# A change to a kernel

A Trainium2 kernel in raw Bass. Each change is traced through the code before it is run; then its result is given, and at the end why.

## The inputs

From the reference program:

~~~python
kernel_name = 'mk_decoder_postln_d2_seqx_r2_49fa31'
~~~

The reference program's inputs, by name, type and shape:

~~~text
x: float32 [2, 2048, 512]
ctx_1024: float32 [2, 77, 512]
L0_attn_A: float32 [512, 16, 16]
L0_attn_Bp: float32 [512, 16]
L0_attn_Cp: float32 [512, 16]
L0_attn_Dp: float32 [512]
L0_attn_Wg: float32 [512, 512]
L0_attn_bg: float32 [512]
L0_attn_gamma: float32 [512]
L0_attn_beta: float32 [512]
L0_xattn_Wk: float32 [512, 512]
L0_xattn_Wv: float32 [512, 512]
L0_xattn_bv: float32 [512]
L0_xattn_Wq: float32 [512, 512]
L0_xattn_bq: float32 [512]
L0_xattn_Wo: float32 [512, 512]
L0_xattn_bo: float32 [512]
L0_ffn_w_gate: float32 [1536, 512]
L0_ffn_w_up: float32 [1536, 512]
L0_ffn_w_down: float32 [512, 1536]
L1_attn_in_proj_w: float32 [2048, 512]
L1_attn_conv_w: float32 [1024, 1, 4]
L1_attn_conv_b: float32 [1024]
L1_attn_x_proj_w: float32 [33, 1024]
L1_attn_dt_proj_w: float32 [1024, 1]
L1_attn_dt_proj_b: float32 [1024]
L1_attn_A_log: float32 [16]
L1_attn_D: float32 [1024]
L1_attn_out_proj_w: float32 [512, 1024]
L1_attn_ln_g: float32 [1024]
L1_attn_ln_b: float32 [1024]
L1_xattn_Wq: float32 [512, 512]
L1_xattn_bq: float32 [512]
L1_xattn_Wk: float32 [512, 512]
L1_xattn_bk: float32 [512]
L1_xattn_Wv: float32 [512, 512]
L1_xattn_bv: float32 [512]
L1_xattn_Wo: float32 [512, 512]
L1_xattn_bo: float32 [512]
L1_ffn_rhs: float32 [512, 512]
~~~

## The kernel

This version passes the check below. Parts that the changes do not touch are left out, as marked.

~~~python
from contextlib import ExitStack
import numpy as np
import concourse.bass as bass
from concourse import mybir
ALU = mybir.AluOpType
ACT = mybir.ActivationFunctionType
AX = mybir.AxisListType
F32 = mybir.dt.float32
BF16 = mybir.dt.bfloat16
I16 = mybir.dt.int16
B, L, D = 2, 2048, 512
T = B * L
P = 128
KD = D // P
# ... lines 15 to 21 left out
GB = 4
# ... lines 23 to 25 left out
MAGIC = 12582912.0
# ... lines 27 to 34 left out
        for i, sem in enumerate(self.sems):
# ... lines 36 to 41 left out
    def sb(self, name, shape, dt=F32):
        return self.ctx.enter_context(self.nc.sbuf_tensor(f"{self.stage}_{name}", shape, dt))
    def ps(self, name, shape, dt=F32):
        return self.ctx.enter_context(self.nc.psum_tensor(f"{self.stage}_{name}", shape, dt))
    def sem(self, name, free=0):
        self.sems.append(self.nc.alloc_semaphore(name=f"{self.stage}_{name}"))
        if free:
            self.free[self.sems[-1].name] = free
        return self.sems[-1]
# ... lines 51 to 55 left out
def front_stage(nc, x_t, wg_t, bg, xgp, ac_pk, b_pk, dp_pk, e0, mask, ident, keep, hp_d, ctx_t, cw, ffn_w, ffn_t):
# ... lines 57 to 67 left out
    with ExitStack() as ctx:
        s = Scope(nc, ctx, "gp")
        msk, idn = s.sb("msk", [P, P]), s.sb("idn", [P, P])
# ... lines 71 to 74 left out
        w, bias = s.sb("w", [P, KD, D]), s.sb("bias", [P, KD])
# ... lines 76 to 99 left out
        mm, gated, prod, stored = s.sem("mm"), s.sem("gated"), s.sem("prod"), s.sem("stored")
# ... lines 101 to 440 left out
def ssm_stage(nc, xgp, keep, hp_d, mask, ygp):
# ... lines 442 to 446 left out
    with ExitStack() as ctx:
# ... lines 448 to 456 left out
        rg = s.sb("rg", [P, 2, GB, P])
        S = s.sb("S", [P, 2, GB, CW])
# ... lines 459 to 463 left out
        stored, bex, b0x, bdx, tbx, obx, rgd, vmm, sev, kmm, kad, ymm, yev = [
# ... lines 465 to 612 left out
NU = 4
# ... lines 614 to 616 left out
        self.st = s.sb(name + "_st", [P, NU, parts, 6])
        self.mv = s.sb(name + "_mv", [P, NU, 2])
        self.sd = s.sb(name + "_sd", [P, NU])
        self.rs = s.sb(name + "_rs", [P, NU])
        self.stats, self.seen, self.aggr, self.root, self.rstd = [
            s.sem(f"{name}_{n}") for n in ("stats", "seen", "aggr", "root", "rstd")]
# ... lines 623 to 635 left out
def attn0_stage(nc, ygp, x_d, gamma, beta, bo, ident, keep, x2_d, amax_d):
    SC = float(D) ** -0.5
    NB = T // P // NU
# ... lines 639 to 642 left out
    with ExitStack() as ctx:
        s = Scope(nc, ctx, "at0")
        idn = s.sb("idn", [P, P])
        gm, bt = s.sb("gm", [P, D]), s.sb("bt", [P, D])
        one = s.sb("one", [1, P])
        eps = s.sb("eps", [P, 1])
# ... lines 649 to 658 left out
        st, mv = s.sb("st", [P, 3, NU, 6]), s.sb("mv", [P, 3, NU, 2])
        sd, rs, mr = s.sb("sd", [P, 3, NU]), s.sb("rs", [P, 3, NU]), s.sb("mr", [P, 3, NU])
        yps = s.ps("yps", [P, NU, D])
        big = s.ps("big", [P, 2, D])
        sps = s.ps("sps", [P, D])
        pps = s.ps("pps", [P, NU, P])
        cst, set_, out, stored, amf = s.sem("cst"), s.sem("set"), s.sem("out"), s.sem("stored"), s.sem("amf")
        yin, xin = [s.sem("yin0"), s.sem("yin1")], [s.sem("xin0"), s.sem("xin1")]
        ytr, aok, agm, abt, sums, x1ok, xtr, xte = [s.sem(n) for n in ("ytr", "aok", "agm", "abt", "sums", "x1ok", "xtr", "xte")]
        sc, mxo, nmo, ex, rpo, prn, ptr, pte, vo, res, x2ok, amo = [s.sem(n) for n in (
            "sc", "mxo", "nmo", "ex", "rpo", "prn", "ptr", "pte", "vo", "res", "x2ok", "amo")]
        stats, aggr, root, rstd, mrs = [s.sem(n) for n in ("stats", "aggr", "root", "rstd", "mrs")]
# ... lines 671 to 881 left out
        self.col, self.red, self.chain, self.ok = [s.sem(f"{name}_{n}") for n in ("col", "red", "chain", "ok")]
# ... lines 883 to 905 left out
def ffn_stage(nc, R, downT, ffn_t, ident, x2_d, amx_d, up_d, gate_d, g2_d, x3_d):
    NB = T // TB
    NG = NB * HB_
    NO, NZ, NC_ = 6, 3, 6
# ... lines 910 to 912 left out
    with ExitStack() as ctx:
        s = Scope(nc, ctx, "ff")
        idn = s.sb("idn", [P, P])
        scx = s.sb("scx", [P, 10])
        xs, gs, us, s2, os_ = [Scale(s, n, (scx[:, 2 * i:2 * i + 1], scx[:, 2 * i + 1:2 * i + 2])) for i, n in enumerate(("xs", "gs", "us", "s2", "os"))]
# ... lines 918 to 921 left out
        magic, eps = s.sb("magic", [P, 1]), s.sb("eps", [P, 1])
# ... lines 923 to 938 left out
        d1, d2, d3, dpr, r1, r2, dmm, res, rin, yok, yst = [s.sem(n) for n in ("d1", "d2", "d3", "dpr", "r1", "r2", "dmm", "res", "rin", "yok", "yst")]
        st = [s.sem(f"st{n}") for n in range(NO)]
# ... lines 941 to 1231 left out
        def _(dve):
# ... lines 1233 to 1302 left out
            def product(n, p=None):
# ... lines 1304 to 1307 left out
                nc.vector.scalar_tensor_tensor(out=o_, in0=o_, scalar=MAGIC, in1=gq, op0=ALU.subtract, op1=ALU.mult).then_inc(dpr, 1)
            def round_o(n, p=None):
# ... lines 1310 to 1312 left out
                nc.vector.tensor_scalar(o_, o_, os_.mul, MAGIC, ALU.mult, ALU.add).then_inc(r1, 1)
                dve.wait_ge(r1, 1 + k)
                nc.vector.tensor_scalar(o_, o_, MAGIC, None, ALU.subtract).then_inc(r2, 1)
            def finish(n):
                v = n % 2
                dve.wait_ge(rin, 1 + n * 16 + 16)
                for u in range(NU):
                    dve.wait_ge(dmm, 1 + n * NU + u + 1)
                    nc.vector.scalar_tensor_tensor(out=x[:, u], in0=ps[:, v * NU + u], scalar=os_.s, in1=x[:, u], op0=ALU.mult, op1=ALU.add).then_inc(res, 1)
                for u in range(NU):
                    dve.wait_ge(res, 1 + n * NU + u + 1)
                    nc.vector.bn_stats(nn.st[:, u, 0], x[:, u]).then_inc(nn.stats, 1)
# ... lines 1325 to 1337 left out
            dve.wait_ge(os_.ok, 2)
# ... lines 1339 to 1360 left out
def inner_stage(nc, x3_d, ident, win_t, conv_w, conv_b, xp_t, dtw, dtb, a_log, sel_b, keepA, flag, u_d, dt_d, w_d, xd_d, xt_d):
    NB = T // TB
    with ExitStack() as ctx:
        s = Scope(nc, ctx, "in")
        idn = s.sb("idn", [P, P])
# ... lines 1366 to 1412 left out
        def _(sp):
            sp.dma_start(idn[:], ident).then_inc(idl, 16)
# ... lines 1415 to 1454 left out
        def _(pe):
# ... lines 1456 to 1500 left out
            nc.tensor.transpose(ps[0:3, 0, 0:P], q3[:], idn[:]).then_inc(bt, 1)
# ... lines 1502 to 1504 left out
            nc.tensor.transpose(ps[0:1, 0, 0:P], vm[:], idn[:]).then_inc(bt, 1)
        @block.scalar
        def _(act):
            def copy_xt(n):
                act.wait_ge(xts, 1 + n * 16)
                for k in range(KD):
                    r = n * RG + k
                    act.wait_ge(rmm, 1 + r + 1)
                    nc.scalar.copy(xt[:, k], ps[:, r % 2]).then_inc(rev, 1)
            def copy_xi(n, c):
# ... lines 1515 to 1519 left out
                nc.scalar.copy(xi[:, n % 2, c, 3:], ps[:, r % 2]).then_inc(rev, 1)
            def copy_halo(n):
                act.wait_ge(rev, 1 + n * RG)
                act.wait_ge(cv, 1 + (n - 1) * CB)
                nc.scalar.copy(xi[:, n % 2, :, 0:3], xi[:, (n - 1) % 2, :, TB:TB + 3]).then_inc(halo, 1)
            def copy_xd(m):
# ... lines 1526 to 1529 left out
                nc.scalar.copy(xd[:], px[0:NX]).then_inc(xde, 1)
            def exps(m, cs):
                act.wait_ge(pdm, 1 + m + 1)
                for c in cs:
                    act.wait_ge(pt1, 1 + max(m - 1, 0) * CB + (c + 1 if m else 0))
                    nc.scalar.activation(E[:, c], px[:], ACT.Abs, scale=wd[:, c:c + 1], bias=bd[:, c:c + 1]).then_inc(ab, 1)
                for c in cs:
                    act.wait_ge(wst[m % 2][c], 1 + m // 2 * 16)
                    nc.scalar.activation(V[:, m % 2, c], px[:], ACT.Relu, scale=wd[:, c:c + 1], bias=bd[:, c:c + 1]).then_inc(rl, 1)
# ... lines 1539 to 1541 left out
            def logs(m, cs):
                for c in cs:
# ... lines 1544 to 1546 left out
                    nc.scalar.activation(lb[:, i % LB], Wm[:, m % 2, c], ACT.Ln, bias=1.0).then_inc(ln, 1)
# ... lines 1548 to 1556 left out
            for n in range(NB + 2):
# ... lines 1558 to 1584 left out
                if n == NB:
# ... lines 1586 to 1588 left out
                    nc.scalar.activation(vb[:, 1], eb[:], ACT.Ln, bias=1.0).then_inc(bl, 1)
        @block.gpsimd
        def _(pool):
            nc.gpsimd.memset(one[:], 1.0).then_inc(ones, 1)
            nc.gpsimd.memset(q3[:], -3.0e38).then_inc(bq, 1)
            def one_plus(m, c):
# ... lines 1595 to 1597 left out
                nc.gpsimd.tensor_scalar(Wm[:, m % 2, c], E[:, c], 1.0, 1.0, ALU.mult, ALU.add).then_inc(p1, 1)
            def less_one(m, c):
                pool.wait_ge(*after(m, c, p1, p1v))
                nc.gpsimd.tensor_scalar(Wm[:, m % 2, c], Wm[:, m % 2, c], 1.0, -1.0, ALU.mult, ALU.add).then_inc(w1, 1)
            def lost(m, c):
                pool.wait_ge(*after(m, c, w1, w1v))
                nc.gpsimd.tensor_tensor(E[:, c], E[:, c], Wm[:, m % 2, c], ALU.subtract).then_inc(r0, 1)
            def relu_plus(m, c):
                pool.wait_ge(*after(m, c, r0, r0v))
                pool.wait_ge(rl, 1 + m * CB + c + 1)
                nc.gpsimd.tensor_tensor(V[:, m % 2, c], V[:, m % 2, c], E[:, c], ALU.add).then_inc(pt1, 1)
# ... lines 1609 to 1630 left out
        def _(dve):
# ... lines 1632 to 1637 left out
            nc.vector.tensor_reduce(slow[:], keepA[:], AX.X, ALU.max).then_inc(nok, 1)
            nc.vector.tensor_reduce(fast[:], keepA[:], AX.X, ALU.min).then_inc(nok, 1)
            def conv(n, c):
# ... lines 1641 to 1645 left out
                nc.vector.tensor_scalar(a, xi[:, n % 2, c, 3:], cw[:, c, 3:4], cb[:, c:c + 1], ALU.mult, ALU.add).then_inc(cvc, 1)
# ... lines 1647 to 1653 left out
            def extremes(m):
                dve.wait_ge(xde, 1 + m + 1)
                nc.vector.tensor_reduce(xmx[:, m:m + 1], xd[:], AX.X, ALU.max).then_inc(xr_, 1)
                nc.vector.tensor_reduce(xmn[:, m:m + 1], xd[:], AX.X, ALU.min).then_inc(xr_, 1)
            def largest_u(m, h):
                cs = slice(h * (CB // 2), (h + 1) * (CB // 2))
                dve.wait_ge(uok, 1 + m * CB + CB)
                nc.vector.tensor_reduce(mxu[:, m, cs], u[:, m % 2, cs], AX.X, ALU.max, apply_absolute_value=True).then_inc(umd, 1)
            def dts(m, cs):
                for c in cs:
# ... lines 1664 to 1666 left out
                    nc.vector.tensor_tensor(lb[:, i % LB], lb[:, i % LB], V[:, m % 2, c], ALU.add).then_inc(ds, 1)
# ... lines 1668 to 1671 left out
            def gather_bounds():
# ... lines 1673 to 1675 left out
                nc.vector.tensor_reduce(q3[0:1, 0:1], xmx[0:1], AX.X, ALU.max).then_inc(bq, 1)
                nc.vector.tensor_scalar(xmn[:], xmn[:], -1.0, None, ALU.mult).then_inc(bv, 1)
                dve.wait_ge(bv, 2)
                nc.vector.tensor_reduce(q3[0:1, 1:2], xmn[0:1], AX.X, ALU.max).then_inc(bq, 1)
                nc.vector.tensor_tensor(xmx[:], xmx[:], xmn[:], ALU.max).then_inc(bv, 1)
                nc.vector.tensor_reduce(um[:], mxu[:].rearrange("p n c -> p c n"), AX.X, ALU.max).then_inc(bv, 1)
# ... lines 1682 to 1684 left out
                nc.vector.tensor_reduce(q3[0:NX, 2:3], xmx[:], AX.X, ALU.max).then_inc(bq, 1)
            def spread_bounds():
                dve.wait_ge(bt, 2)
                nc.vector.tensor_reduce(q1[:], ps[0:3, 0, 0:P], AX.X, ALU.max).then_inc(bd1, 1)
                dve.wait_ge(bd1, 2)
                nc.vector.tensor_scalar(dg[:], idn[0:3, 0:3], q1[:, 0:1], None, ALU.mult).then_inc(bd1, 1)
            def bounds_of_dt():
# ... lines 1692 to 1700 left out
                nc.vector.reciprocal(slow[:], slow[:]).then_inc(nok, 1)
                dve.wait_ge(ak, 6)
                nc.vector.tensor_tensor(vb[:, 0], vb[:, 0], bd[:], ALU.add).then_inc(ak, 1)
                dve.wait_ge(ak, 7)
                nc.vector.tensor_scalar(vb[:, 0], vb[:, 0], 40.0, None, ALU.min).then_inc(bv, 1)
            def bounds():
# ... lines 1707 to 1712 left out
                nc.vector.scalar_tensor_tensor(out=hb_[:, 0], in0=eb[:], scalar=slow[:, 0:1], in1=um[:], op0=ALU.add, op1=ALU.mult).then_inc(ak, 1)
                nc.vector.tensor_tensor(hb_[:, 1], eb[:], um[:], ALU.mult).then_inc(ak, 1)
                dve.wait_ge(ak, 11)
                nc.vector.tensor_reduce(viol[:, 0:2], hb_[:], AX.X, ALU.max).then_inc(ak, 1)
# ... lines 1717 to 1721 left out
                nc.vector.tensor_reduce(vm[:], viol[:], AX.X, ALU.max).then_inc(vt, 1)
            def softplus(m, c):
# ... lines 1724 to 1726 left out
                nc.vector.tensor_scalar(Wm[:, m % 2, c], E[:, c], 1.0, 1.0, ALU.mult, ALU.add).then_inc(p1v, 1)
                dve.wait_ge(*after(m, c, p1, p1v))
                nc.vector.tensor_scalar(Wm[:, m % 2, c], Wm[:, m % 2, c], 1.0, -1.0, ALU.mult, ALU.add).then_inc(w1v, 1)
                dve.wait_ge(*after(m, c, w1, w1v))
                nc.vector.tensor_tensor(E[:, c], E[:, c], Wm[:, m % 2, c], ALU.subtract).then_inc(r0v, 1)
                dve.wait_ge(*after(m, c, r0, r0v))
                dve.wait_ge(rl, 1 + m * CB + c + 1)
                nc.vector.tensor_tensor(V[:, m % 2, c], V[:, m % 2, c], E[:, c], ALU.add).then_inc(pt1v, 1)
# ... lines 1735 to 1774 left out
            nc.vector.tensor_reduce(flag[:], ps[0:1, 0, 0:P], AX.X, ALU.max).then_inc(vt, 1)
# ... lines 1776 to 1778 left out
TC = 1024
ON_POOL = (4, 7, 10)
ON_PE = (0, 3, 6, 9, 12)
def scan_stage(nc, keepA, flag, ident, win_t, dt_d, w_d, xd_d, xt_d, y_d, z_d):
# ... lines 1783 to 1788 left out
    RX, RZ, RH = 4, 4, 3
    TQ = TC // P
    FIRST = min(n for n in range(NS) if n not in ON_POOL + ON_PE)
    with ExitStack() as ctx:
        s = Scope(nc, ctx, "sc")
        idn = s.sb("idn", [P, P])
        Bm, Cm = s.sb("Bm", [P, NS, TC]), s.sb("Cm", [P, NZ, TC])
        dt, w = s.sb("dt", [P, 2, TC]), s.sb("w", [P, 2, TC])
        X = s.sb("X", [P, RX, TC])
# ... lines 1798 to 1862 left out
        def _(sp):
            sp.dma_start(idn[:], ident).then_inc(cst, 16)
# ... lines 1865 to 1917 left out
        def _(pool):
            def products(k):
# ... lines 1920 to 1925 left out
                nc.gpsimd.tensor_tensor(X[:, k % RX], Bm[:, n], w[:, j % 2], ALU.mult).then_inc(db, 1)
# ... lines 1927 to 1937 left out
        def _(act):
# ... lines 1939 to 1945 left out
            def carry(k):
# ... lines 1947 to 1953 left out
                if i % CPB == 0:
                    nc.scalar.copy(hc[:, k % CU:k % CU + 1], last).then_inc(hcs, 1)
            def columns(i):
# ... lines 1957 to 1959 left out
                nc.scalar.copy(ct[:, i % 2].rearrange("p b n -> p (b n)"), tp[:, 0:TQ * NS]).then_inc(ctk, 1)
# ... lines 1961 to 1969 left out
            def store(j):
# ... lines 1971 to 1973 left out
                nc.scalar.copy(yo[:], yp[:]).then_inc(yev, 1)
                act.wait_ge(yev, 1 + j + 1)
                act.dma_start(y_d[c * P:(c + 1) * P, i * TC:(i + 1) * TC], yo[:]).then_inc(yst, 16)
            def keep_z(t):
                act.wait_ge(zm, 1 + (t + 1) * KD)
                act.wait_ge(zst, 1 + t * 16)
                nc.scalar.copy(zo[:], zp[:]).then_inc(zev, 1)
# ... lines 1981 to 2000 left out
        def _(pe):
            pe.wait_ge(cst, 17)
            def rows(i, k):
                pe.wait_ge(crd, 1 + (i + 1) * 16)
                pe.wait_ge(tc, 1 + turned(k) * TQ)
                for b in range(TQ):
                    nc.tensor.transpose(tp[:, b * NS:(b + 1) * NS], cr[:, b * P:(b + 1) * P], idn[0:NS, 0:NS]).then_inc(ctm, 1)
# ... lines 2008 to 2019 left out
            def add(k):
# ... lines 2021 to 2054 left out
        def _(dve):
# ... lines 2056 to 2059 left out
            with dve.If(clips == 0):
                for k in range(NU_):
# ... lines 2062 to 2075 left out
                    nc.vector.tensor_tensor_scan(h, a, X[:, k % RX], 0.0 if first else hc[:, k % CU:k % CU + 1], ALU.mult, ALU.add).then_inc(sn, 1)
# ... lines 2077 to 2081 left out
            with dve.If(clips == 1):
                with dve.Fori(0, B) as b:
                    for r in range(CPB):
                        with dve.Fori(0, CB) as c:
                            for n in range(NS):
# ... lines 2087 to 2106 left out
                                else:
                                    nc.vector.scalar_tensor_tensor(out=tmp[:], in0=a[:, 0:1], scalar=hc[:, bass.ds(c * NS + n, 1)], in1=x[:, 0:1], op0=ALU.mult, op1=ALU.add)
                                    dve.drain()
                                    nc.vector.tensor_scalar(h[:, 0:1], tmp[:], 100.0, -100.0, ALU.min, ALU.max)
                                with dve.Fori(1, TC) as t:
                                    dve.drain()
                                    nc.vector.scalar_tensor_tensor(out=tmp[:], in0=a[:, bass.ds(t, 1)], scalar=h[:, bass.ds(t - 1, 1)], in1=x[:, bass.ds(t, 1)], op0=ALU.mult, op1=ALU.add)
# ... lines 2114 to 2122 left out
def outer_stage(nc, ln_g, ln_b, skip, wout_t, y_d, u_d, z_d, x3_d, x4_d):
    with ExitStack() as ctx:
# ... lines 2125 to 2128 left out
        eps = s.sb("eps", [P, 1])
# ... lines 2130 to 2137 left out
        names = ("cst", "yin0", "yin1", "uin", "zin", "xin0", "xin1", "mm", "ctr", "sqd", "vm", "sd", "rs", "nr", "gb", "du", "gz", "om", "ook",
                 "st", "seen", "zs", "win", "ys", "qs")
        q = {n: s.sem(n) for n in names}
        q["res"] = s.sem("res", free=NU)
        s.start()
        block = ctx.enter_context(nc.Block())
        NB = T // TB
# ... lines 2145 to 2153 left out
        def _(sp):
# ... lines 2155 to 2167 left out
            def store(m):
                sp.wait_ge(q["ook"], 1 + m * NU + NU)
                sp.dma_start(xo[m], o[:]).then_inc(q["st"], 16)
# ... lines 2171 to 2189 left out
            def back(m, v):
                store(m - 1)
                for a in range(NU):
                    sp.wait_ge(q["ook"], 1 + m * NU + a + 1)
                    sp.dma_start(xo[m, :, a], o[:, a]).then_inc(q["st"], 16)
            blocks(front, pair, back)
            sp.wait_ge(q["st"], 1 + (NB - 1 + NU) * 16)
        @block.gpsimd
        def _(pool):
            nc.gpsimd.memset(mean[:], 1.0 / DI).then_inc(q["cst"], 16)
            nc.gpsimd.memset(eps[:], EPS).then_inc(q["cst"], 16)
# ... lines 2201 to 2205 left out
            def half_sums(n, v):
                pool.wait_ge(q[f"yin{v}"], 1 + (n - v) * 8 + 16)
                pool.wait_ge(q["mm"], 1 + n)
                for k in range(CB // 2):
                    nc.gpsimd.tensor_tensor(yh[:, k], y[:, v, k], y[:, v, k + CB // 2], ALU.add).then_inc(q["ys"], 1)
            def half_squares(n):
                pool.wait_ge(q["vm"], 1 + n)
                for k in range(CB // 2):
                    pool.wait_ge(q["sqd"], 1 + n * CB + 2 * k + 2)
                    nc.gpsimd.tensor_tensor(qh[:, k], sq[:, k], sq[:, k + CB // 2], ALU.add).then_inc(q["qs"], 1)
# ... lines 2216 to 2227 left out
        def _(pe):
# ... lines 2229 to 2235 left out
            def variances(n):
                pe.wait_ge(q["sd"], 1 + n)
# ... lines 2238 to 2241 left out
            def project(m, v, tiles):
                pe.wait_ge(q["win"], 17)
                for a in tiles:
                    pe.wait_ge(q["res"], 1 + m * NU + a + 1)
# ... lines 2246 to 2261 left out
        def _(act):
# ... lines 2263 to 2269 left out
            def root(n):
                act.wait_ge(q["vm"], 1 + n + 1)
                nc.scalar.activation(rt[:, 0], pm[:, 1], ACT.Sqrt, bias=eps[:]).then_inc(q["sd"], 1)
# ... lines 2273 to 2275 left out
            def affine(n, v):
                for c in range(CB):
                    act.wait_ge(q["nr"], 1 + n * CB + c + 1)
                    nc.scalar.activation(y[:, v, c], y[:, v, c], ACT.Identity, bias=bc[:, c:c + 1], scale=gc[:, c:c + 1]).then_inc(q["gb"], 1)
# ... lines 2280 to 2284 left out
            def pair(n, m, v, more):
                squares(n, v)
                if m:
                    nn.take_root(nc, act, m - 1, eps[:])
# ... lines 2289 to 2291 left out
            def back(m, v):
                nn.take_root(nc, act, m - 1, eps[:])
                nn.take_root(nc, act, m, eps[:])
            blocks(front, pair, back)
        @block.vector
        def _(dve):
            def centre(n, v):
                dve.wait_ge(q["mm"], 1 + n + 1)
                for k in range(CB // 2):
                    both = y[:, v, k:CB:CB // 2]
                    nc.vector.tensor_tensor(both, both, pm[:, 0].unsqueeze(1).broadcast_to([P, 2, TB]), ALU.subtract).then_inc(q["ctr"], 1)
            def scale_skip(n, v):
                dve.wait_ge(q["sd"], 1 + n + 1)
                nc.vector.reciprocal(rt[:, 1], rt[:, 0]).then_inc(q["rs"], 1)
# ... lines 2306 to 2310 left out
                for c in range(CB):
                    dve.wait_ge(q["gb"], 1 + n * CB + c + 1)
                    nc.vector.scalar_tensor_tensor(out=y[:, v, c], in0=u[:, c], scalar=dc[:, c:c + 1], in1=y[:, v, c], op0=ALU.mult, op1=ALU.add).then_inc(q["du"], 1)
            def residual(m, v, tiles):
                dve.wait_ge(q[f"xin{v}"], 1 + (m - v) * 8 + 16)
                for a in tiles:
                    dve.wait_ge(q["om"], 1 + m * NU + a + 1)
                    nc.vector.tensor_tensor(x[:, v, a], po[:, a], x[:, v, a], ALU.add).then_inc(q["res"], 1)
            def norm(m, v):
                for a in range(NU):
                    stats(m, v, a)
                nn.mean_rstd(nc, dve, m)
                apply(m, v)
            def stats(m, v, a):
                dve.wait_ge(q["res"], 1 + NU + m * NU + a + 1)
                nc.vector.bn_stats(nn.st[:, a, 0], x[:, v, a]).then_inc(nn.stats, 1)
            def apply(m, v):
                for a in range(NU):
                    dve.wait_ge(q["st"], 1 + m * 16)
# ... lines 2330 to 2333 left out
            def pair(n, m, v, more):
                centre(n, v)
                if m:
                    residual(m - 1, v, (3,))
                    norm(m - 1, v)
                residual(m, 1 - v, (0,))
                scale_skip(n, v)
                residual(m, 1 - v, (1, 2))
            def back(m, v):
                residual(m - 1, 1 - v, (3,))
                norm(m - 1, 1 - v)
                for a in range(NU):
                    residual(m, v, (a,))
                    stats(m, v, a)
# ... lines 2348 to 2352 left out
def final_stage(nc, x4_d, ident, wq, bq, wo_, bo, rhs_t, keep, out_d):
    SC = 1.0 / float(np.sqrt(np.float32(HD)))
    HK = HB4 * LC
    NB = T // TB
    NX_ = 3
    with ExitStack() as ctx:
        s = Scope(nc, ctx, "fi")
        idn = s.sb("idn", [P, P])
        wqs, wos = s.sb("wq", [P, KD, D]), s.sb("wo", [P, KD, D])
        bqs, bor, eps = s.sb("bq", [P, KD]), s.sb("bo", [P, D]), s.sb("eps", [P, 1])
        rhs = s.sb("rhs", [P, KD, D])
        rq = s.sb("rq", [P, KD, D], BF16)
        rs_, ri = s.sb("rs", [P, KD]), s.sb("ri", [P, KD])
        rg, rb = s.sb("rg", [P, D]), s.sb("rb", [P, KD, P])
        kbd = s.sb("kbd", [P, B, KD, HK])
        x, xt = s.sb("x", [P, NX_, NU, D]), s.sb("xt", [P, KD, TB])
        qt = s.sb("qt", [P, KD, TB])
        pr = s.sb("pr", [P, NU, NH, LC])
        pt = s.sb("pt", [LC, NH, TB])
# ... lines 2372 to 2378 stand in the diff
        sd, rstd = s.sb("sd", [P, 2, NU]), s.sb("rstd", [P, 2, NU])
        big = s.ps("big", [P, NU, D])
        scp = s.ps("scp", [P, KD, D])
        ldi, ldq, ldo, ldr, ldb, ldc = [s.sem(n) for n in ("ldi", "ldq", "ldo", "ldr", "ldb", "ldc")]
        xin = [s.sem(f"xin{v}") for v in range(NX_)]
        set_, zero, keys = s.sem("set"), s.sem("zero"), s.sem("keys")
        w1, w2, w4, w5, wt, wte = [s.sem(n) for n in ("w1", "w2", "w4", "w5", "wt", "wte")]
        xtr, xte, qm, qe, xbo = [s.sem(n) for n in ("xtr", "xte", "qm", "qe", "xbo")]
        sc, mxo, sub, ex, smo, rpo, prn, ptr, pte, pv, ate = [s.sem(n) for n in (
# ... lines 2388 to 2399 stand in the diff
            return NU * sum(len(slots(j)) for j in range(n + 1))
        @block.sync
        def _(sp):
            w = lambda a: a.rearrange("(k p) e -> p k e", p=P)
            def load_x(n):
                sp.dma_start(x[:, n % NX_], xr[n]).then_inc(xin[n % NX_], 16)
            sp.dma_start(idn[:], ident).then_inc(ldi, 16)
# ... lines 2407 to 2410 left out
            load_x(1)
            sp.dma_start(rhs[:], w(rhs_t)).then_inc(ldr, 16)
            sp.dma_start(wos[:], w(wo_)).then_inc(ldo, 16)
            load_x(2)
            for n in range(1, NB + 2):
# ... lines 2416 to 2425 stand in the diff
            nc.gpsimd.memset(kbd[:], 0.0).then_inc(zero, 1)
            pool.wait_ge(ldc, 17)
            for n in range(NB):
                for a in range(NU):
                    pool.wait_ge(rpo, 1 + n * NU + a + 1)
# ... lines 2431 to 2436 stand in the diff
            def queries(n):
                pe.wait_ge(xin[n % NX_], 1 + (n // NX_ + 1) * 16)
                for k in range(KD):
                    if n:
                        pe.wait_ge(pte, 1 + (n - 1) * NU * KD + 2 * KD + k + 1)
                    for a in range(NU):
                        last = nc.tensor.transpose(big[:, k, a * P:(a + 1) * P], x[:, n % NX_, a, k * P:(k + 1) * P], idn[:])
# ... lines 2444 to 2446 left out
                for e in range(KD):
                    for k in range(KD):
                        last = nc.tensor.matmul(big[:, e], wqs[:, k, e * P:(e + 1) * P], xt[:, k], start=(k == 0), stop=(k == KD - 1))
# ... lines 2450 to 2456 left out
            def project(m, a):
                pe.wait_ge(ate, 1 + m * KD + KD)
                if m:
                    pe.wait_ge(ia, 1 + (m - 1) * NU + a + 1)
# ... lines 2461 to 2463 left out
                for k in range(KD):
                    last = nc.tensor.matmul(big[:, a], att[:, k, a * P:(a + 1) * P], wos[:, k], start=(k == 0), stop=(k == KD - 1))
                last.then_inc(om, 1)
            def turn(n, a):
                pe.wait_ge(prn, 1 + n * NU + a + 1)
                for j in range(KD):
                    if a == 3 and n + 1 < NB:
                        pe.wait_ge(qe, 1 + (n + 1) * KD + j + 1)
                    elif a:
                        pe.wait_ge(pte, 1 + n * NU * KD + (a - 1) * KD + j + 1)
                    elif n:
                        pe.wait_ge(res, 1 + (n - 1) * NU + j + 1)
                    else:
                        pe.wait_ge(qe, 1 + j + 1)
                    for h in range(HB4):
                        last = nc.tensor.transpose(big[0:LC, j, h * P:(h + 1) * P], pr[:, a, j * HB4 + h], idn[:])
                    last.then_inc(ptr, 1)
            def values(n):
                pe.wait_ge(pte, 1 + (n + 1) * NU * KD)
                for h in range(NH):
                    g = (h % HB4) * HD
                    last = nc.tensor.matmul(big[g:g + HD, h // HB4], keep["v1"][:, n // CPB, h * HD:(h + 1) * HD], pt[:, h], start=True, stop=True)
                    if h % HB4 == HB4 - 1:
                        last.then_inc(pv, 1)
            def weights():
                pe.wait_ge(w5, 2)
                for k in range(KD):
                    pe.wait_ge(ate, 1 + k + 1)
                    for e in range(KD):
                        nc.tensor.transpose(big[:, k, e * P:(e + 1) * P], rhs[:, e, k * P:(k + 1) * P], idn[:])
                pe.wait_ge(sub, 1 + NU * KD)
                pe.wait_ge(w4, 1 + KD)
                for e in range(KD):
                    last = nc.tensor.transpose(scp[:, 0, e * P:(e + 1) * P], rb[:, e], idn[:])
                last.then_inc(wt, 1)
                pe.wait_ge(wte, 3)
            def int8(m):
                for a in range(NU):
# ... lines 2502 to 2504 left out
                    for k in range(KD):
                        last = nc.tensor.transpose(big[:, a, k * P:(k + 1) * P], q5[:, a, k * P:(k + 1) * P], idn[:])
                    last.then_inc(qtr, 1)
                for a in range(NU):
                    pe.wait_ge(qte, 1 + m * NU + a + 1)
# ... lines 2510 to 2515 stand in the diff
                for a in range(NU):
                    if n < NB:
                        scores(n, a)
                    if n:
                        project(n - 1, a)
                if n < NB:
                    turn(n, 0)
                    turn(n, 1)
                    turn(n, 2)
                    if n + 1 < NB:
# ... lines 2526 to 2532 stand in the diff
        @block.scalar
        def _(act):
            act.wait_ge(set_, 2)
            def queries(n):
                for k in range(KD):
                    act.wait_ge(xtr, 1 + n * KD + k + 1)
                    nc.scalar.copy(xt[:, k], big[:, k]).then_inc(xte, 1)
                act.wait_ge(ldb, 17)
                for e in range(KD):
                    act.wait_ge(qm, 1 + n * KD + e + 1)
                    nc.scalar.activation(qt[:, e], big[:, e], ACT.Identity, bias=bqs[:, e:e + 1]).then_inc(qe, 1)
# ... lines 2544 to 2546 left out
            def turned(n, a):
                act.wait_ge(pv, 1 + n * KD)
                for j in range(KD):
                    act.wait_ge(ptr, 1 + (n * NU + a) * KD + j + 1)
                    nc.scalar.copy(pt[:, j * HB4:(j + 1) * HB4, a * P:(a + 1) * P],
                                   big[0:LC, j].rearrange("p (h t) -> p h t", t=P)).then_inc(pte, 1)
            def attended(n):
                act.wait_ge(om, 1 + n * NU)
                for e in range(KD):
                    act.wait_ge(pv, 1 + n * KD + e + 1)
                    nc.scalar.copy(att[:, e], big[:, e]).then_inc(ate, 1)
            def integers(m):
                act.wait_ge(im, 1 + m * NU)
                for a in range(NU):
                    act.wait_ge(qtr, 1 + m * NU + a + 1)
                    nc.scalar.copy(qbt[:, a].rearrange("p k t -> p (k t)"), big[:, a]).then_inc(qte, 1)
            def roots(n):
                k = slots(n)
# ... lines 2565 to 2578 stand in the diff
                    if n + 1 < NB:
                        queries(n + 1)
                    turned(n, 3)
                    attended(n)
                if n == 0:
# ... lines 2584 to 2591 stand in the diff
            for g in range(HB4):
                rows = slice(g * HD, (g + 1) * HD)
                for b in range(B):
                    nc.vector.tensor_copy(kbd[rows, b, :, g * LC:(g + 1) * LC], keep["k1"][rows, :, b * LC:(b + 1) * LC]).then_inc(keys, 1)
            def weights():
                dve.wait_ge(ldr, 17)
                nc.vector.tensor_reduce(rs_[:], rhs[:], AX.X, ALU.max, apply_absolute_value=True).then_inc(w1, 1)
# ... lines 2599 to 2601 left out
                nc.vector.reciprocal(ri[:], rs_[:]).then_inc(w1, 1)
                dve.wait_ge(w1, 4)
                for e in range(KD):
                    nc.vector.tensor_scalar(rhs[:, e], rhs[:, e], ri[:, e:e + 1], MAGIC, ALU.mult, ALU.add).then_inc(w2, 1)
                dve.wait_ge(w2, 1 + KD)
                nc.vector.tensor_scalar(rhs[:], rhs[:], MAGIC, None, ALU.subtract).then_inc(w5, 1)
                for e in range(KD):
                    nc.vector.tensor_copy(rb[:, e], rs_[:, e:e + 1].broadcast_to([P, P])).then_inc(w4, 1)
            def less_max(n, a):
# ... lines 2611 to 2614 left out
                nc.vector.tensor_reduce(m4, sv, AX.X, ALU.max).then_inc(mxo, 1)
                dve.wait_ge(mxo, 1 + n * NU + a + 1)
                dve.wait_ge(ptr, 1 + max((n - 1) * NU + a + 1, 0) * KD)
                for j in range(KD):
                    nc.vector.tensor_tensor(pv_[:, j], sv[:, j], m4[:, j].unsqueeze(2).broadcast_to([P, HB4, LC]), ALU.subtract).then_inc(sub, 1)
            def sums(n, a):
                dve.wait_ge(ex, 1 + n * NU + a + 1)
                dve.wait_ge(prn, 1 + max((n - 1) * NU + a + 1, 0))
                nc.vector.tensor_reduce(sm[:, a], pr[:, a], AX.X, ALU.add).then_inc(smo, 1)
# ... lines 2624 to 2644 stand in the diff
                nc.vector.tensor_tensor(r5[:, a], big[:, a], x[:, m % NX_, a], ALU.add).then_inc(res, 1)
            def aggregate(n):
                dve.wait_ge(stats, 1 + counted[0])
                for k in slots(n):
                    for a in range(NU):
                        nc.vector.bn_aggr(mv[:, k, a], st[:, k, a]).then_inc(aggr, 1)
            def inverse(n):
                k = slots(n)
                used = slice(k[0], k[-1] + 1)
                dve.wait_ge(root, 1 + n)
                nc.vector.reciprocal(rstd[:, used], sd[:, used]).then_inc(rsd, 1)
                dve.wait_ge(rsd, 1 + n)
            def normal(out, src, k, a):
                return nc.vector.tensor_scalar(out, src, mv[:, k, a, 0:1], rstd[:, k, a:a + 1], ALU.subtract, ALU.mult)
            def round5(m):
                for a in range(NU):
                    normal(x5[:, a], r5[:, a], 0, a).then_inc(x5ok, 1)
                for a in range(NU):
                    dve.wait_ge(x5ok, 1 + m * NU + a + 1)
                    nc.vector.tensor_reduce(lm[:, a:a + 1], x5[:, a], AX.X, ALU.max, apply_absolute_value=True).then_inc(la, 1)
                dve.wait_ge(la, 1 + m * NU + NU)
                nc.vector.tensor_scalar(ls[:], lm[:], 1e-12, 1.0 / 127.0, ALU.max, ALU.mult).then_inc(lb, 1)
                dve.wait_ge(lb, 1 + m + 1)
                nc.vector.reciprocal(li[:], ls[:]).then_inc(lc, 1)
                dve.wait_ge(lc, 1 + m + 1)
                dve.wait_ge(qtr, 1 + m * NU)
                for a in range(NU):
                    nc.vector.tensor_scalar(q5[:, a], x5[:, a], li[:, a:a + 1], MAGIC, ALU.mult, ALU.add).then_inc(qa, 1)
# ... lines 2673 to 2679 stand in the diff
                    rescale(f)
                for a in range(NU):
                    if cur:
                        less_max(n, a)
                    if old:
                        if a < 2:
                            add_x5(f, 2 * a)
                            add_x5(f, 2 * a + 1)
                        else:
                            stats_y6(f, 2 * a - 4)
                            stats_y6(f, 2 * a - 3)
                    if cur and (a < 3 or not mid):
                        sums(n, a)
                    if mid:
                        residual(m, a)
                if mid:
                    for a in range(NU):
                        dve.wait_ge(res, 1 + m * NU + a + 1)
                        stats_of(0, a, r5)
                if slots(n):
                    aggregate(n)
                if cur and mid:
                    sums(n, 3)
                if slots(n):
                    inverse(n)
                if mid:
# ... lines 2706 to 2714 stand in the diff
        keep = {"k1": sb("k1", [P, KD, B * LC]), "v1": sb("v1", [LC, B, D])}
        keepA, flag = sb("A", [P, NS]), sb("flag", [1, 1])
        d = {n: dram(nc, "d_" + n, sh) for n, sh in (
            ("xg", [D, TAU, CW]), ("yg", [D, TAU, CW]), ("hp", [D, 2 * TAU]),
            ("x2", [T, D]), ("amx", [P, 1]), ("x3", [T, D]), ("x4", [T, D]),
# ... lines 2720 to 2781 left out
~~~

## The check

Each version is built for the chip and then run in the instruction-level simulator with its race detector on. The run must end, and the outputs must be finite and agree with the reference within bounds. A version can fail by a data race, a semaphore race, a deadlock, NaN or inf, wrong values, a read of memory that it has not written, or a refusal by the build. The simulator fills memory that was never written with NaN and refuses most reads of bytes that still belong to an earlier tile.

## Change 1, to the kernel above

~~~diff
--- before.py
+++ after.py
@@ -2372,7 +2372,7 @@
         mx, sm, rp = s.sb("mx", [P, NU, NH]), s.sb("sm", [P, NU, NH]), s.sb("rp", [P, NU, NH])
         att = s.sb("att", [P, KD, TB])
         r5, x5 = s.sb("r5", [P, NU, D]), s.sb("x5", [P, NU, D])
-        q5, y6 = s.sb("q5", [P, NU, D]), s.sb("y6", [P, NU, D])
+        q5, y6 = s.sb("q5", [P, NU, D]), s.sb("y6", [P, 2, NU, D])
         qbt = s.sb("qbt", [P, NU, KD, P], BF16)
         ls, li, lm = s.sb("ls", [P, NU]), s.sb("li", [P, NU]), s.sb("lm", [P, NU])
         st, mv = s.sb("st", [P, 2, NU, 6]), s.sb("mv", [P, 2, NU, 2])
@@ -2388,12 +2388,16 @@
             "sc", "mxo", "sub", "ex", "smo", "rpo", "prn", "ptr", "pte", "pv", "ate")]
         om, res, stats, aggr, root, rsd, x5ok, la, lb, lc, qa, qk = [s.sem(n) for n in (
             "om", "res", "stats", "aggr", "root", "rsd", "x5ok", "la", "lb", "lc", "qa", "qk")]
-        qtr, qte, im, ia, ib, ok, stored = [s.sem(n) for n in ("qtr", "qte", "im", "ia", "ib", "ok", "stored")]
+        qtr, qte, im, ia, ib, ok = [s.sem(n) for n in ("qtr", "qte", "im", "ia", "ib", "ok")]
+        stored = [s.sem(f"stored{v}") for v in range(2)]
+        eag, ert, ers, ex5, ela, elb, elc, eqa, eqk, eyg, eyt, eys = [s.sem(n) for n in (
+            "eag", "ert", "ers", "ex5", "ela", "elb", "elc", "eqa", "eqk", "eyg", "eyt", "eys")]
         s.start()
         block = ctx.enter_context(nc.Block())
         xr = x4_d.rearrange("(n a p) d -> n p a d", a=NU, p=P)
         orr = out_d.rearrange("(n a p) d -> n p a d", a=NU, p=P)
         CPB = NB // B
+        F = NB - 1
         def slots(n):
             return [k for k, j in ((0, n - 1), (1, n - 2)) if 0 <= j < NB]
         def normed(n):
@@ -2416,10 +2420,14 @@
                 if n + 2 < NB:
                     sp.wait_ge(res, 1 + n * NU)
                     load_x(n + 2)
-                if n >= 2:
+                if 2 <= n <= NB:
                     sp.wait_ge(ok, 1 + (n - 1) * NU)
-                    sp.dma_start(orr[n - 2], y6[:]).then_inc(stored, 16)
-            sp.wait_ge(stored, 1 + NB * 16)
+                    sp.dma_start(orr[n - 2], y6[:, n % 2]).then_inc(stored[n % 2], 16)
+            for a in range(NU):
+                sp.wait_ge(ok, 1 + F * NU + a + 1)
+                sp.dma_start(orr[F, :, a], y6[:, F % 2, a]).then_inc(stored[F % 2], 16)
+            sp.wait_ge(stored[0], 1 + NB // 2 * 16)
+            sp.wait_ge(stored[1], 1 + (NB // 2 - 1 + NU) * 16)
         @block.gpsimd
         def _(pool):
             nc.gpsimd.memset(eps[:], EPS).then_inc(set_, 1)
@@ -2431,6 +2439,9 @@
                     nc.gpsimd.tensor_tensor(pr[:, a], pr[:, a], rp[:, a].unsqueeze(2).broadcast_to([P, NH, LC]), ALU.mult).then_inc(prn, 1)
                     pool.wait_ge(xtr, 1 + (n + 1) * KD)
                     nc.gpsimd.tensor_tensor(x[:, n % NX_, a], x[:, n % NX_, a], bor[:], ALU.add).then_inc(xbo, 1)
+            for a in range(NU):
+                pool.wait_ge(ia, 1 + (F - 1) * NU + a + 1)
+                nc.gpsimd.tensor_tensor(y6[:, (F - 1) % 2, a], y6[:, (F - 1) % 2, a], x5[:, a], ALU.add).then_inc(ib, 1)
         @block.tensor
         def _(pe):
             pe.wait_ge(ldi, 17)
@@ -2510,6 +2521,27 @@
                     for k in range(KD):
                         last = nc.tensor.matmul(big[:, a], qbt[:, a, k], rq[:, k], start=(k == 0), stop=(k == KD - 1))
                     last.then_inc(im, 1)
+            def last_int8():
+                def turn_q(a):
+                    pe.wait_ge(eqk, 1 + a + 1)
+                    for k in range(KD):
+                        last = nc.tensor.transpose(big[:, a, k * P:(k + 1) * P], q5[:, a, k * P:(k + 1) * P], idn[:])
+                    last.then_inc(qtr, 1)
+                def multiply(a):
+                    pe.wait_ge(qte, 1 + F * NU + a + 1)
+                    for k in range(KD):
+                        last = nc.tensor.matmul(big[:, a], qbt[:, a, k], rq[:, k], start=(k == 0), stop=(k == KD - 1))
+                    last.then_inc(im, 1)
+                pe.wait_ge(res, 1 + NB * NU - 1)
+                turn_q(0)
+                turn_q(1)
+                multiply(0)
+                multiply(1)
+                turn_q(2)
+                multiply(2)
+                pe.wait_ge(res, 1 + NB * NU)
+                turn_q(3)
+                multiply(3)
             queries(0)
             pe.wait_ge(keys, 1 + HB4 * B)
             for n in range(NB + 1):
@@ -2526,7 +2558,9 @@
                         queries(n + 1)
                     turn(n, 3)
                     values(n)
-                if n:
+                if n == NB:
+                    last_int8()
+                elif n:
                     int8(n - 1)
                 else:
                     weights()
@@ -2565,14 +2599,25 @@
                 used = slice(k[0], k[-1] + 1)
                 act.wait_ge(aggr, 1 + normed(n))
                 nc.scalar.activation(sd[:, used], mv[:, used, :, 1], ACT.Sqrt, bias=eps[:]).then_inc(root, 1)
+            def root_r5(a):
+                act.wait_ge(eag, 1 + a + 1)
+                nc.scalar.activation(sd[:, 0, a:a + 1], mv[:, 0, a, 1:2], ACT.Sqrt, bias=eps[:]).then_inc(ert, 1)
+            def root_y6(f, a=None):
+                us = slice(0, NU) if a is None else slice(a, a + 1)
+                act.wait_ge(eyg, 1 + NU + (0 if a is None else a + 1))
+                nc.scalar.activation(sd[:, 1, us], mv[:, 1, us, 1], ACT.Sqrt, bias=eps[:]).then_inc(eyt, 1)
+            def last_integer(a):
+                act.wait_ge(im, 1 + F * NU)
+                act.wait_ge(qtr, 1 + F * NU + a + 1)
+                nc.scalar.copy(qbt[:, a].rearrange("p k t -> p (k t)"), big[:, a]).then_inc(qte, 1)
             queries(0)
-            for n in range(NB + 2):
+            for n in range(NB + 1):
                 if n < NB:
                     for a in range(NU):
                         exps(n, a)
                     turned(n, 0)
                     turned(n, 1)
-                if slots(n):
+                if slots(n) and n < NB:
                     roots(n)
                 if n < NB:
                     turned(n, 2)
@@ -2584,8 +2629,19 @@
                     act.wait_ge(wt, 2)
                     nc.scalar.copy(rq[:], big[:]).then_inc(wte, 1)
                     nc.scalar.copy(rg[:], scp[:, 0]).then_inc(wte, 1)
-                elif n <= NB:
+                elif n < NB:
                     integers(n - 1)
+            root_r5(0)
+            root_r5(1)
+            root_y6(F - 1)
+            root_r5(2)
+            last_integer(0)
+            last_integer(1)
+            last_integer(2)
+            root_r5(3)
+            last_integer(3)
+            for a in range(NU):
+                root_y6(F, a)
         @block.vector
         def _(dve):
             dve.wait_ge(zero, 2)
@@ -2624,21 +2680,23 @@
                 dve.wait_ge(smo, 1 + n * NU + a + 1)
                 nc.vector.reciprocal(rp[:, a], sm[:, a]).then_inc(rpo, 1)
             def rescale(f):
-                dve.wait_ge(stored, 1 + f * 16)
                 dve.wait_ge(wte, 3)
                 for a in range(NU):
-                    dve.wait_ge(im, 1 + f * NU + a + 1)
-                    nc.vector.scalar_tensor_tensor(out=y6[:, a], in0=big[:, a], scalar=ls[:, a:a + 1], in1=rg[:], op0=ALU.mult, op1=ALU.mult).then_inc(ia, 1)
+                    rescale_tile(f, a)
+            def rescale_tile(f, a):
+                dve.wait_ge(stored[f % 2], 1 + f // 2 * 16)
+                dve.wait_ge(im, 1 + f * NU + a + 1)
+                nc.vector.scalar_tensor_tensor(out=y6[:, f % 2, a], in0=big[:, a], scalar=ls[:, a:a + 1], in1=rg[:], op0=ALU.mult, op1=ALU.mult).then_inc(ia, 1)
             def add_x5(f, a):
                 dve.wait_ge(ia, 1 + f * NU + a + 1)
-                nc.vector.tensor_tensor(y6[:, a], y6[:, a], x5[:, a], ALU.add).then_inc(ib, 1)
+                nc.vector.tensor_tensor(y6[:, f % 2, a], y6[:, f % 2, a], x5[:, a], ALU.add).then_inc(ib, 1)
             counted = [0]
             def stats_of(k, a, src):
                 nc.vector.bn_stats(st[:, k, a], src[:, a]).then_inc(stats, 1)
                 counted[0] += 1
             def stats_y6(f, a):
                 dve.wait_ge(ib, 1 + f * NU + a + 1)
-                stats_of(1, a, y6)
+                stats_of(1, a, y6[:, f % 2])
             def residual(m, a):
                 dve.wait_ge(om, 1 + m * NU + a + 1)
                 dve.wait_ge(xbo, 1 + m * NU + a + 1)
@@ -2673,7 +2731,71 @@
                 for a in range(NU):
                     dve.wait_ge(qa, 1 + m * NU + a + 1)
                     nc.vector.tensor_scalar(q5[:, a], q5[:, a], MAGIC, None, ALU.subtract).then_inc(qk, 1)
-            for n in range(NB + 2):
+            def spread_r5(a):
+                dve.wait_ge(res, 1 + F * NU + a + 1)
+                stats_of(0, a, r5)
+                dve.wait_ge(stats, 1 + counted[0])
+                nc.vector.bn_aggr(mv[:, 0, a], st[:, 0, a]).then_inc(eag, 1)
+            def spread_y6(f, a):
+                stats_y6(f, a)
+                dve.wait_ge(stats, 1 + counted[0])
+                nc.vector.bn_aggr(mv[:, 1, a], st[:, 1, a]).then_inc(eyg, 1)
+            def round_tile(a):
+                dve.wait_ge(ert, 1 + a + 1)
+                nc.vector.reciprocal(rstd[:, 0, a:a + 1], sd[:, 0, a:a + 1]).then_inc(ers, 1)
+                dve.wait_ge(ers, 1 + a + 1)
+                dve.wait_ge(ib, 1 + (F - 1) * NU + a + 1)
+                normal(x5[:, a], r5[:, a], 0, a).then_inc(ex5, 1)
+                dve.wait_ge(ex5, 1 + a + 1)
+                nc.vector.tensor_reduce(lm[:, a:a + 1], x5[:, a], AX.X, ALU.max, apply_absolute_value=True).then_inc(ela, 1)
+                dve.wait_ge(ela, 1 + a + 1)
+                nc.vector.tensor_scalar(ls[:, a:a + 1], lm[:, a:a + 1], 1e-12, 1.0 / 127.0, ALU.max, ALU.mult).then_inc(elb, 1)
+                dve.wait_ge(elb, 1 + a + 1)
+                nc.vector.reciprocal(li[:, a:a + 1], ls[:, a:a + 1]).then_inc(elc, 1)
+                dve.wait_ge(elc, 1 + a + 1)
+                dve.wait_ge(qtr, 1 + F * NU)
+                nc.vector.tensor_scalar(q5[:, a], x5[:, a], li[:, a:a + 1], MAGIC, ALU.mult, ALU.add).then_inc(eqa, 1)
+                dve.wait_ge(eqa, 1 + a + 1)
+                nc.vector.tensor_scalar(q5[:, a], q5[:, a], MAGIC, None, ALU.subtract).then_inc(eqk, 1)
+            def finish_tile(f, a):
+                dve.wait_ge(eyt, 1 + 1 + a + 1)
+                nc.vector.reciprocal(rstd[:, 1, a:a + 1], sd[:, 1, a:a + 1]).then_inc(eys, 1)
+                dve.wait_ge(eys, 1 + 1 + a + 1)
+                normal(y6[:, f % 2, a], y6[:, f % 2, a], 1, a).then_inc(ok, 1)
+            def last_blocks():
+                f = F - 1
+                rescale(f)
+                residual(F, 0)
+                spread_r5(0)
+                spread_y6(f, 0)
+                spread_y6(f, 1)
+                round_tile(0)
+                residual(F, 1)
+                spread_r5(1)
+                spread_y6(f, 2)
+                spread_y6(f, 3)
+                round_tile(1)
+                residual(F, 2)
+                spread_r5(2)
+                dve.wait_ge(eyt, 2)
+                nc.vector.reciprocal(rstd[:, 1], sd[:, 1]).then_inc(eys, 1)
+                dve.wait_ge(eys, 2)
+                for a in range(NU):
+                    normal(y6[:, f % 2, a], y6[:, f % 2, a], 1, a).then_inc(ok, 1)
+                round_tile(2)
+                residual(F, 3)
+                spread_r5(3)
+                rescale_tile(F, 0)
+                add_x5(F, 0)
+                round_tile(3)
+                spread_y6(F, 0)
+                for a in range(1, NU):
+                    rescale_tile(F, a)
+                    add_x5(F, a)
+                    finish_tile(F, a - 1)
+                    spread_y6(F, a)
+                finish_tile(F, NU - 1)
+            for n in range(NB):
                 m, f = n - 1, n - 2
                 cur, mid, old = n < NB, 0 <= m < NB, f >= 0
                 if old:
@@ -2706,9 +2828,10 @@
                     round5(m)
                 if old:
                     for a in range(NU):
-                        normal(y6[:, a], y6[:, a], 1, a).then_inc(ok, 1)
+                        normal(y6[:, f % 2, a], y6[:, f % 2, a], 1, a).then_inc(ok, 1)
                 if n == 0:
                     weights()
+            last_blocks()
 def build(nc, x_d, x_t, ctx_t, w, ident, mask, e0, sel, out_d):
     with ExitStack() as ctx:
         sb = lambda n, sh: ctx.enter_context(nc.sbuf_tensor("keep_" + n, sh, F32))
~~~

### Trace

1. Hunks in order.
 - `y6` becomes `[P, 2, NU, D]`, indexed by block parity.
 - `stored` becomes two semaphores, twelve new ones (`eag`..`eys`) appear, and `F = NB - 1`.
 - SP stores blocks 0..F-1 whole from `y6[:, n % 2]`, then block F by tile.
 - Pool adds `x5` into `y6` for block F-1.
 - PE gains `last_int8` in place of `int8(NB - 1)`; it uses the `big` banks, `q5`, `qbt`, `qtr` and `im`.
 - ACT drops its last `roots` and `integers` trips and gains `root_r5`, `root_y6` and `last_integer`.
 - DVE ends its loop at `range(NB)` and runs `last_blocks()`.

2. Constants. T=4096. `xt` is [P, KD, TB] and is filled from banks of D=512 columns, so TB=512, NB=8, F=7, NU=KD=4. The final stage's passing waits all carry a base of 1, so every semaphore of that stage starts at 1.

3. Space. `y6` grows by 4·512·4 = 8 KiB per partition. LC, which sizes `pr` and `kbd`, is in lines left out, so no total can be formed; nothing printed shows an overflow.

4. SP counts. For n=2..8 the wait is `ok` ≥ 1+(n-1)·4. Block f=n-2 is complete at 1+4(f+1), the same number. At n=8, f=6: 29. The tiles of block 7 wait for 30..33. `stored[0]` receives blocks 0, 2, 4, 6: 64, and the final wait is 1+64. `stored[1]` receives 1, 3, 5 and four tiles: 48+64=112, and the wait is 1+(3+4)·16=113. Both totals agree.

5. Can `stored[1]` be met by the wrong store? `rescale_tile(7, a)` waits for 49, meaning blocks 1, 3, 5. Tile 0's store can be in flight when the waits for a=2 and 3 come, but the same engine already saw 49 at a=0, from stores that are all complete, and that store depends on a later `ok`. Block 5's store itself follows `rescale(5)`, which waited for 33. The threshold is thus never reached by a stray increment.

6. `ib` now has two writers. DVE adds 4 per block for f=0..5: value 25. Before `rescale(6)`, `stats_y6(5, 3)` waited for 25, so those increments have landed. Pool waits `ia` ≥ 26+a, then takes `ib` to 26..29. DVE's next increment is in `add_x5(7, 0)`, after `spread_y6(6, 3)` waited for 29. No wait can be met by the other engine's increments. Pool's operands are SBUF fp32, legal for that engine.

7. Who owns `x5` while Pool reads it? Block 6's `x5` came from `round5(6)`, which waits for `x5ok`, before `rescale(6)` raises `ia`. `round_tile(a)` overwrites `x5[:, a]` only after `ib` ≥ 1+24+a+1, which is Pool's add of that tile. `y6[:, 0]` was filled by rescale, and `ia` covers that write. Closed.

8. `big` banks: one [P, 512] fp32 slice is 2 KiB, so index a is a bank. `project(7, a)` waits `ia` ≥ 1+24+a+1, after block 6's rescale read bank a. `residual(7, a)` reads it and raises `res`. PE waits `res` ≥ 32, three tiles of block 7, before `turn_q(0..2)`, and 33 before `turn_q(3)`. Within a bank: transpose, `qtr`, ACT copy, `qte`, matmul, `im`, DVE read. While DVE reads bank 3 in `residual(7, 3)`, PE and ACT are on banks 0..2. The bank rule in the Trainium skill's PSUM page, that two engines may not share a bank and quadrant at once, is respected.

9. Counts on the shared semaphores. After `int8(6)`: `qtr`=29, `qte`=29, `im`=29. Turn order 0,1,2,3 gives `qtr` 30..33, matching `1 + F * NU + a + 1`; multiplies also run 0,1,2,3. `last_integer` waits `im` ≥ 29, so all readers of the old `qbt` are finished. `round_tile` waits `qtr` ≥ 29 before overwriting `q5`.

10. Deadlock, walked through.
 - DVE: `rescale(6)` needs `int8(6)`, issued by PE at n=7. `residual(7, 0)` needs `project(7, 0)`; then `spread_r5(0)` sets `eag`=2.
 - ACT `root_r5(0)` frees `round_tile(0)`. `spread_y6(6, 2..3)` needs only Pool. `root_r5(1)` frees `round_tile(1)`. `root_y6(6)` needs `eyg` ≥ 5, reached at `spread_y6(6, 3)`, before DVE waits `eyt` ≥ 2. `root_r5(2)` needs `eag` ≥ 4, from `spread_r5(2)`.
 - PE turns 0 and 1 (`eqk` 2, 3), ACT copies them, PE multiplies 0 and 1. `turn_q(2)` needs `eqk` ≥ 4 from `round_tile(2)`, which does not depend on PE's later work.
 - DVE at `rescale_tile(7, 0)` needs `im` ≥ 30, from `multiply(0)`: available. `round_tile(3)` needs `root_r5(3)`, behind `last_integer(2)`, behind `turn_q(2)`: available.
 - `finish_tile(7, 0)` needs `root_y6(7, 0)`, behind `last_integer(3)`, behind `turn_q(3)`, which needs `eqk` ≥ 5 from `round_tile(3)`, issued earlier on DVE. No cycle appears.

11. New counts of the tail. `eyg`: 5 after block 6, then 6+a; `root_y6(F, a)` waits 1+4+a+1 = 6+a. `eyt`: 2, then 3+a; `finish_tile` waits 3+a. `eys`: 2, then 3+a; same. `eag`, `ert`, `ers`, `ex5`, `ela`, `elb`, `elc`, `eqa` and `eqk` step once per tile in tile order, and each wait is 1+a+1.

12. Same-engine reads after writes, since the VectorE page of the Trainium skill says the pipeline drain does not make them safe. `bn_stats` to `bn_aggr` has `wait_ge(stats, 1 + counted[0])`; each step of `round_tile` has its own wait. Does `rescale_tile(7, a)` see `ls[:, a]`? Yes: `elb` was awaited in `round_tile(a)`, issued before it for every a, tile 3 included. `normal` on block 6 reads `mv[:, 1]` after `eyt`, which ACT raised only after `eyg`, and `rstd` after `eys`.

13. Overwrites across engines. `sd[:, 0, a]` is rewritten after `eag`, issued after `inverse(7)` waited for `rsd`. `sd[:, 1, 0]` is rewritten after `eyg` ≥ 6, later than DVE's `eys` ≥ 2. `mv[:, 1, 0]` is rewritten after `eyt` ≥ 2, so ACT has finished reading it.

14. Removed trips. ACT `roots` runs n=1..7 and DVE `inverse` runs the same; `integers` runs m=0..6, and `last_integer` supplies block 7. The dropped n=8 and 9 trips of DVE held block 6's finish and block 7's work, all present in `last_blocks` but for block 6's add of `x5`, which Pool now does. Shapes hold: `y6[:, f % 2]` is [P, NU, D], and `orr[F, :, a]` matches `y6[:, F % 2, a]`.

15. Weighing. No fault was found. The riskiest new access is Pool's read of `x5` beside DVE's per-tile overwrite, closed by `dve.wait_ge(ib, 1 + (F - 1) * NU + a + 1)`. What remains is the unseen SBUF total and the omitted lines. The forecast is that the version passes.

Verdict before the run: it passes the check (chance of passing: 88 in 100).

### Result

The version passed the check. It also gave the right result on a Trainium2 chip.

## Why change 1 passed

A near version failed with a data race:

~~~text
RaceCondition: Single-core race (core 0)
READ(fi_r5) without proper synchronization with prior op WRITE(fi_r5) which is DVE instruction #3807, but this READ is only synchronized with DVE instructions through #3803.
Prior Instruction I-42509 : DVE TensorTensor wait:S[fi_xbo]>=30 out=[dt.float32@fi_r5_set:[[2048, 128], [1, 512]]] in=[dt.float32@fi_big_set:[[2048, 128], [1, 512]], dt.float32@fi_x_set+2048:[[6144, 128], [1, 512]]] op=AluOpType.add  update:S[fi_res]++1
Current Instruction I-42510 : DVE BNStats out=[dt.float32@fi_st_set:[[48, 128], [1, 6]]] in=[dt.float32@fi_r5_set:[[2048, 128], [1, 512]]]  update:S[fi_stats]++1
~~~

From that version to this one:

~~~diff
--- before.py
+++ after.py
@@ -2733,4 +2733,5 @@
                     nc.vector.tensor_scalar(q5[:, a], q5[:, a], MAGIC, None, ALU.subtract).then_inc(qk, 1)
             def spread_r5(a):
+                dve.wait_ge(res, 1 + F * NU + a + 1)
                 stats_of(0, a, r5)
                 dve.wait_ge(stats, 1 + counted[0])
~~~

The easiest place to break is the vector engine reading its own fresh result. `last_blocks` issues `residual(F, a)`, which writes `r5[:, a]`, and directly after it `spread_r5(a)`, whose `bn_stats` reads `r5[:, a]`. In `spread_r5`, `dve.wait_ge(res, 1 + F * NU + a + 1)` holds the read back; for a=0, F=7 it asks for 30, the value `residual(7, 0)` leaves in `res`.

The near version lacks only that line. Its message names I-42509, the `TensorTensor` that writes `fi_r5`, and I-42510, the `BNStats` that reads it. The first waits for `fi_xbo` at 30 (1 + 7·4 + 0 + 1) and reads `x` at offset 2048, slot 7 % 3 = 1, so the pair is `residual(7, 0)` and `spread_r5(0)`. The read was synchronized only through DVE #3803, while the write is #3807.

The message supplies the rule: queue order alone does not order this read. The Trainium skill's VectorE page agrees that the drain does not make a same-engine read after write safe. Before the change the main loop had the same guard, `dve.wait_ge(res, 1 + m * NU + a + 1)` ahead of `stats_of(0, a, r5)`; the new tail does not run that loop and needs its own.

The trace in hindsight. The forecast was right. Step 12 comes closest to the deciding point: it cites the VectorE rule and checks `bn_stats` to `bn_aggr`, the steps of `round_tile`, `ls`, `mv` and `rstd`. It leaves out the pair that the near version breaks, the write of `r5` in `residual` and its read in `spread_r5`. Step 15 ranks Pool's read of `x5` as riskiest; that risk is real, and its guard on `ib` holds.



Step 3 rested on left-out lines, since LC is not printed; the pass settles that the 8 KiB growth fits. The pass also bears out steps 9 to 11, whose counts and deadlock walk agree on recount. The right result on the chip is reported separately from the check.

To carry over. When a pipelined tail is peeled into per-tile helpers on the vector engine, check each helper's first read against the instruction issued just before it: a value that engine has just written needs a wait that covers the write, or an explicit drain, before the read; for `r5` the main loop had a wait on the writer's semaphore.
